# A change to a kernel

A Trainium2 kernel in Tile for eight cores. Each change is traced through the code before it is run; then its result is given, and at the end why.

## The inputs

From the reference program:

~~~python
kernel_name = 'mk_vit_tower_cls_d1_tok_img512_r4_650008'
~~~

The reference program's inputs, by name, type and shape, before any split over the cores:

~~~text
x: bfloat16 [64, 3, 224, 224]
cls_tok: bfloat16 [1, 1, 128]
L0_tok_W_main: bfloat16 [64, 768]
L0_tok_b_main: bfloat16 [64]
L0_tok_W_sx: bfloat16 [16, 768]
L0_tok_b_sx: bfloat16 [16]
L0_tok_W_sy: bfloat16 [16, 768]
L0_tok_b_sy: bfloat16 [16]
L0_tok_ln_g: bfloat16 [128]
L0_tok_ln_b: bfloat16 [128]
L0_attn_w_qkv: bfloat16 [384, 128]
L0_attn_w_proj: bfloat16 [128, 128]
L0_attn_b_proj: bfloat16 [128]
L0_ffn_router_w: bfloat16 [64, 128]
L0_ffn_bias: bfloat16 [64]
L0_ffn_shared_w_gate: bfloat16 [2, 64, 128]
L0_ffn_shared_w_up: bfloat16 [2, 64, 128]
L0_ffn_shared_w_down: bfloat16 [2, 128, 64]
L0_ffn_w_gate: bfloat16 [64, 64, 128]
L0_ffn_w_up: bfloat16 [64, 64, 128]
L0_ffn_w_down: bfloat16 [64, 128, 64]
~~~

## The kernel

This version passes the check below.

~~~python
import numpy as np
import ml_dtypes
import concourse.bass as bass
from concourse import mybir
BF = mybir.dt.bfloat16
F16 = mybir.dt.float16
F32 = mybir.dt.float32
AF = mybir.ActivationFunctionType
ALU = mybir.AluOpType
AX = mybir.AxisListType
PSUM = bass.MemoryType.PSUM
T = 394
S = 197
CAP = 2364.0
DELTA = 4.0
GROUP = [list(range(8))]
TS = (0, 98, 197, 295)
RS = (0, 98, 197, 295)
def input_shard_spec():
    return {}
def _consts():
    I = np.eye(128, dtype=np.float32)
    C = I - 1.0 / 128
    M = [C.copy()] + [np.zeros((128, 128), np.float32) for _ in range(4)]
    for o in range(16):
        M[1][80 + o] = C[64 + o]
        M[2][64 + o] = C[80 + o]
        M[3][112 + o] = C[96 + o]
        M[4][96 + o] = C[112 + o]
    sel = np.zeros((128, 128), np.float32)
    for r in range(128):
        sel[r // 2, r] = 1.0
    cn = np.zeros((128, 2), np.float32)
    cn[0:98, 0] = 1.0
    cn[0:99, 1] = 1.0
    R = np.zeros((128, 128), np.float32)
    R[:80, :80] = I[:80, :80]
    R[64:80, 80:96] = np.eye(16)
    R[96:112, 96:112] = np.eye(16)
    R[96:112, 112:128] = np.eye(16)
    M.append(R @ C)
    h = np.concatenate(M + [I, sel, cn], 1).astype(np.float16)
    ones = np.full((128, 128), 1.0 / 128, np.float32)
    b = np.concatenate([I, ones, np.ones((128, 32), np.float32)], 1).astype(ml_dtypes.bfloat16)
    f = np.zeros((128, 4), np.float32)
    f[:, 0] = 1e-5
    f[16::32, 1] = 1.0
    w = np.zeros((8, 8), np.float16)
    for p in range(8):
        w[p, :p] = 1.0
    return h, b, f, w
def kernel(tc, ins, outs):
    nc = tc.nc
    out = outs[0]
    with (
        tc.tile_pool(name="cst", bufs=1) as cst,
        tc.tile_pool(name="img", bufs=2) as img,
        tc.tile_pool(name="wk", bufs=4) as wk,
        tc.tile_pool(name="st", bufs=4) as st,
        tc.tile_pool(name="moe", bufs=3) as mo,
        tc.tile_pool(name="a2p", bufs=8) as a2p,
        tc.tile_pool(name="xp", bufs=3) as xp,
        tc.tile_pool(name="pep", bufs=3) as pep,
        tc.tile_pool(name="pgu", bufs=2, space=PSUM) as pgu,
        tc.tile_pool(name="pfr", bufs=4, space=PSUM) as pfr,
    ):
        _body(tc, nc, ins, out, cst, img, wk, st, mo, a2p, xp, pep, pgu, pfr)
def _body(tc, nc, ins, out, cst, img, wk, st, mo, a2p, xp, pep, pgu, pfr):
    V, A, P, G = nc.vector, nc.scalar, nc.tensor, nc.gpsimd
    pid = nc.sync.partition_id()
    def D(name):
        return ins[name][:]
    ch, cb, cf, cw = _consts()
    h_sb = cst.tile([128, 1026], F16, name="h_sb")
    b_sb = cst.tile([128, 288], BF, name="b_sb")
    f_sb = cst.tile([128, 4], F32, name="f_sb")
    wp_sb = cst.tile([8, 2], F16, name="wp_sb")
    wn = cst.tile([128, 2048], BF, name="wn")
    V.memset(wn[64:128, 0:768], 0.0)
    V.memset(wn[:, 768:1024], 0.0)
    V.memset(wn[:, 1792:2048], 0.0)
    xt = {}
    def load_x(q):
        t = xp.tile([128, 14, 224], BF, name=f"xt{q}", tag="xt")
        for i in range(2):
            for c in range(3):
                src = ins["x"][bass.ds(pid * 2 + (16 * q + i), 1), c, :, :]
                nc.sync.dma_start(
                    out=t[64 * i + 16 * c : 64 * i + 16 * c + 16],
                    in_=src.rearrange("o (ph py) x -> py (o ph) x", py=16),
                )
        xt[q] = t
    load_x(0)
    f2 = "o c y x -> o (c y x)"
    A.dma_start(out=b_sb[:], in_=nc.inline_tensor(cb, name="cb")[:])
    A.dma_start(out=wn[0:64, 0:768], in_=D("L0_tok_W_main").rearrange(f2) if len(ins["L0_tok_W_main"].shape) == 4 else D("L0_tok_W_main"))
    A.dma_start(out=wn[64:80, 0:768], in_=D("L0_tok_W_sx"))
    sy = D("L0_tok_W_sy").rearrange("o (c y) -> o c y", c=3)
    wn3 = wn[:, 0:768].rearrange("o (c y) -> o c y", c=3)
    A.dma_start(out=wn3[96:112, :, 128:256], in_=sy[:, :, 0:128])
    A.dma_start(out=wn3[112:128, :, 0:128], in_=sy[:, :, 128:256])
    G.dma_start(out=h_sb[:], in_=nc.inline_tensor(ch, name="ch")[:])
    G.dma_start(out=f_sb[:], in_=nc.inline_tensor(cf, name="cf")[:])
    A.preload_act_table_set("natural_log_exp_and_others")
    cwd = nc.inline_tensor(cw, name="cw")
    V.memset(wp_sb[:, 1:2], 1.0)
    M = [h_sb[:, 128 * k : 128 * k + 128] for k in range(6)]
    id16, sel = h_sb[:, 768:896], h_sb[0:64, 896:1024]
    idb, onesD, ones32 = b_sb[:, 0:128], b_sb[:, 128:256], b_sb[:, 256:288]
    epsc, onec = f_sb[:, 0:1], f_sb[:, 1:2]
    vec = cst.tile([128, 8], BF, name="vec")
    vecf = cst.tile([128, 8], F32, name="vecf")
    def col(ap):
        return ap.unsqueeze(1)
    V.memset(vec[:], 0.0)
    G.dma_start(out=vec[0:64, 0:1], in_=col(D("L0_tok_b_main")))
    G.dma_start(out=vec[64:80, 0:1], in_=col(D("L0_tok_b_sx")))
    G.dma_start(out=vec[96:112, 0:1], in_=col(D("L0_tok_b_sy")))
    G.dma_start(out=vec[:, 1:2], in_=col(D("L0_tok_ln_g")))
    G.dma_start(out=vec[:, 2:3], in_=col(D("L0_tok_ln_b")))
    G.dma_start(out=vec[:, 3:4], in_=col(D("L0_attn_b_proj")))
    G.dma_start(out=vec[:, 4:5], in_=D("cls_tok").rearrange("a b d -> d (a b)"))
    V.tensor_copy(out=vecf[:], in_=vec[:])
    qkv_n = cst.tile([128, 3, 128], BF, name="qkv_n")
    G.dma_start(out=qkv_n[:], in_=D("L0_attn_w_qkv").rearrange("(t o) d -> o t d", t=3))
    pr_n = cst.tile([128, 128], BF, name="pr_n")
    G.dma_start(out=pr_n[:], in_=D("L0_attn_w_proj"))
    rw_n = cst.tile([64, 128], BF, name="rw_n")
    G.dma_start(out=rw_n[:], in_=D("L0_ffn_router_w"))
    rb = cst.tile([100, 64], BF, name="rb")
    G.dma_start(out=rb[:], in_=D("L0_ffn_bias").partition_broadcast(100))
    load_x(1)
    load_x(2)
    wn3g = cst.tile([128, 2, 4, 128], BF, name="wn3g")
    wn3d = cst.tile([128, 64, 8], BF, name="wn3d")
    for t, n in enumerate(("gate", "up")):
        src = D("L0_ffn_w_" + n).rearrange("e (c h k) d -> c e h k d", c=8, h=2)[bass.ds(pid, 1)]
        for h_ in range(2):
            nc.sync.dma_start(out=wn3g[h_::2, t].rearrange("e k d -> e (k d)"), in_=src[:, :, h_].rearrange("o e k d -> (o e) (k d)"))
    nc.sync.dma_start(out=wn3d[:], in_=D("L0_ffn_w_down").rearrange("e d (c f) -> c d e f", c=8)[bass.ds(pid, 1)].rearrange("o d e f -> (o d) e f"))
    sh_n = cst.tile([128, 3, 128], BF, name="sh_n")
    for t, n in enumerate(("gate", "up")):
        nc.sync.dma_start(out=sh_n[:, t], in_=D("L0_ffn_shared_w_" + n).rearrange("e f d -> (e f) d"))
    nc.sync.dma_start(out=sh_n[:, 2].rearrange("d (e f) -> d e f", e=2), in_=D("L0_ffn_shared_w_down").rearrange("e d f -> d e f"))
    load_x(3)
    nc.sync.dma_start(out=wp_sb[:, 0:1], in_=cwd[bass.ds(pid, 1), :].rearrange("o r -> r o"))
    bc = cst.tile([128, 1], F32, name="bc")
    vec16 = cst.tile([128, 1], F16, name="vec16")
    V.tensor_copy(out=vec16[:], in_=vec[:, 0:1])
    def bank(dt=F32):
        return pfr.tile([128, 512 if dt == F32 else 1024], dt, name="pb", tag="pb")
    def bank2():
        return pgu.tile([128, 2, 512], F32, name="p2", tag="p2")
    wt = cst.tile([128, 16, 128], BF, name="wt")
    V.memset(wt[:], 0.0)
    wtp = [bank(BF), bank(BF)]
    V.tensor_copy(out=wn[:, 1024:1792], in_=wn[:, 0:768])
    wnv = wn[:].rearrange("o (y x) -> o y x", x=16)
    for px in range(16):
        P.transpose(wtp[px // 8][:, 128 * (px % 8) : 128 * (px % 8) + 128], wnv[:, :, px], idb)
    for k in range(2):
        v = wtp[k][:].rearrange("p (x o) -> p x o", o=128)
        V.tensor_copy(out=wt[:, 8 * k : 8 * k + 8, 0:64], in_=v[:, :, 0:64])
        A.copy(out=wt[:, 8 * k : 8 * k + 8, 96:128], in_=v[:, :, 96:128])
        if k == 0:
            A.copy(out=wt[:, 8:16, 64:80], in_=v[:, :, 64:80])
        else:
            A.copy(out=wt[:, 0:8, 80:96], in_=v[:, :, 64:80])
    pb = bank()
    P.matmul(pb[:, 0:1], M[5], vec16[:], start=True, stop=True)
    V.tensor_copy(out=bc[:], in_=pb[:, 0:1])
    wq = cst.tile([128, 128], BF, name="wq")
    wkz = cst.tile([128, 2, 4, 2, 16], BF, name="wkz")
    wv = cst.tile([128, 128], BF, name="wv")
    wpr = cst.tile([128, 128], BF, name="wpr")
    rwT = cst.tile([128, 64], BF, name="rwT")
    rbf = cst.tile([100, 64], F32, name="rbf")
    G.memset(wkz[:], 0.0)
    pb = bank(BF)
    for t in range(3):
        P.transpose(pb[:, 128 * t : 128 * t + 128], qkv_n[:, t, :], idb)
    P.transpose(pb[:, 384:512], pr_n[:], idb)
    P.transpose(pb[:, 512:576], rw_n[:], idb[0:64, 0:64])
    V.tensor_copy(out=wq[:], in_=pb[:, 0:128])
    kv4 = pb[:, 128:256].rearrange("o (j r d) -> o j r d", j=4, r=2)
    for r in range(2):
        V.tensor_copy(out=wkz[:, r, :, r], in_=kv4[:, :, r])
    A.copy(out=wv[:], in_=pb[:, 256:384])
    A.copy(out=wpr[:], in_=pb[:, 384:512])
    V.tensor_copy(out=rwT[:], in_=pb[:, 512:576])
    G.tensor_copy(out=rbf[:], in_=rb[:])
    wmy = cst.tile([128, 12, 128], BF, name="wmy")
    wall = cst.tile([128, 8, 12, 128], BF, name="wall")
    wsh = cst.tile([128, 3, 128], BF, name="wsh")
    def moe_weights():
        pa, pb = bank(BF), bank(BF)
        for t in range(2):
            for k in range(4):
                P.transpose(pa[:, 128 * (4 * t + k) : 128 * (4 * t + k) + 128], wn3g[:, t, k, :], idb)
        wdf = wn3d[:].rearrange("d e f -> d (e f)")
        for k in range(4):
            P.transpose(pb[:, 128 * k : 128 * k + 128], wdf[:, k::4], idb)
        for k in range(3):
            P.transpose(pb[:, 512 + 128 * k : 640 + 128 * k], sh_n[:, k, :], idb)
        V.tensor_copy(out=wmy[:, 0:8].rearrange("p b c -> p (b c)"), in_=pa[:])
        A.copy(out=wmy[:, 8:12].rearrange("p b c -> p (b c)"), in_=pb[:, 0:512])
        V.tensor_copy(out=wsh[:, 0:2].rearrange("p b c -> p (b c)"), in_=pb[:, 512:768])
        V.tensor_scalar(out=wsh[:, 2], in0=pb[:, 768:896], scalar1=0.5, scalar2=None, op0=ALU.mult)
        wf = wall[:].rearrange("p r b c -> p r (b c)")
        with tc.collective(replica_groups=GROUP, shared_outs=[wf], sems=1) as cc:
            (recv,) = cc.sems
            inc = cc.remote_dma_broadcast_einops(wf, wmy[:].rearrange("p b c -> p (b c)"), remote_sem=recv, repeat="R p f -> S p R f")
            cc.wait_inc(recv, inc, acquire=[wf])
    KP = 456
    qk = [cst.tile([128, 3, KP], F16, name=f"qk_{i}") for i in range(4)]
    v17 = [cst.tile([128, 4, 8, 17], F16, name=f"v17_{i}") for i in range(4)]
    hns = [cst.tile([128, KP], F16, name=f"hn_{i}") for i in range(4)]
    for i in range(4):
        G.memset(qk[i][:, :, T:KP], 0.0)
        G.memset(hns[i][:, T:KP], 0.0)
        G.memset(v17[i][:, :, :, 16:17], 1.0)
    ztot = cst.tile([128, 4, 2, 16], F32, name="ztot")
    zer = cst.tile([64, T], F16, name="zer")
    G.memset(zer[:], 0.0)
    onesr = h_sb[0:100, 1024:1026]
    allc = [cst.tile([8, 64], F16, name=f"allc{q}") for q in range(4)]
    KT = ((0, 128), (128, 69))
    def rstd_of(sq, n):
        pv = bank()
        P.matmul(pv[:, 0:n], onesD, sq, start=True, stop=True)
        ln = img.tile([128, T], F32, name="ln", tag="ln")
        A.activation(out=ln[:, 0:n], in_=pv[:, 0:n], func=AF.Ln, bias=epsc)
        rs = wk.tile([128, T], F16, name="rs", tag="rs")
        A.activation(out=rs[:, 0:n], in_=ln[:, 0:n], func=AF.Exp, scale=-0.5)
        return rs
    def center(src, dt, act=False):
        pc = bank()
        P.matmul(pc[:, 0:T], M[0], src, start=True, stop=True)
        hc = wk.tile([128, T], dt, name="hc", tag="hc" if dt == F16 else "hc32")
        V.tensor_copy(out=hc[:], in_=pc[:, 0:T])
        sq = wk.tile([128, T], BF, name="sq", tag="sq")
        if act:
            A.activation(out=sq[:], in_=pc[:, 0:T], func=AF.Square)
        else:
            G.tensor_tensor(out=sq[:], in0=hc[:], in1=hc[:], op=ALU.mult)
        return hc, sq
    res = {}
    exps = []
    def after_exps(ins):
        dep = mybir.DependencyInfo(mybir.DependencyClass.NoSync, mybir.DependencyReason.DATA)
        tc.add_manual_dep(ins.ins, exps[-1].ins.name, dep, reason="table set")
    def front(q):
        x = xt[q]
        pf = bank2()
        for px in range(16):
            for i in range(2):
                P.matmul(
                    pf[:, i, 0:196].rearrange("p (a b) -> p a b", a=14),
                    wt[64 * i : 64 * i + 48, px, :],
                    x[64 * i : 64 * i + 48, :, px::16],
                    start=px == 0,
                    stop=px == 15,
                    tile_position=(64 * i, 0),
                )
        fs = wk.tile([128, 2, 14, 14], F16, name="fs", tag="fs")
        V.tensor_copy(out=fs[:].rearrange("p i a b -> p i (a b)"), in_=pf[:, :, 0:196])
        yield 3.5
        pt = bank()
        ptv = pt[:, 0:392].rearrange("p (i a b) -> p i a b", i=2, a=14)
        for i in range(2):
            P.matmul(ptv[:, i], M[0], fs[:, i], start=True, stop=False)
            P.matmul(ptv[:, i, :, 0:13], M[1], fs[:, i, :, 1:14], start=False, stop=False)
            P.matmul(ptv[:, i, :, 1:14], M[2], fs[:, i, :, 0:13], start=False, stop=False)
            P.matmul(ptv[:, i, 0:13, :], M[3], fs[:, i, 1:14, :], start=False, stop=False)
            P.matmul(ptv[:, i, 1:14, :], M[4], fs[:, i, 0:13, :], start=False, stop=True)
        t0 = wk.tile([128, 392], F16, name="t0", tag="t0")
        V.tensor_scalar(out=t0[:], in0=pt[:, 0:392], scalar1=bc[:], scalar2=None, op0=ALU.add)
        sq = wk.tile([128, T], BF, name="sq", tag="sq")
        if q < 2:
            A.activation(out=sq[:, 0:392], in_=pt[:, 0:392], func=AF.Square, bias=bc[:])
        else:
            G.tensor_tensor(out=sq[:, 0:392], in0=t0[:], in1=t0[:], op=ALU.mult)
        yield 4.0
        rs = rstd_of(sq[:, 0:392], 392)
        t1 = wk.tile([128, 2, 196], F16, name="t1", tag="t1")
        V.tensor_tensor(out=t1[:].rearrange("p i n -> p (i n)"), in0=t0[:], in1=rs[:, 0:392], op=ALU.mult)
        h = wk.tile([128, 2, S], F16, name="h", tag="h")
        V.tensor_scalar(out=h[:, :, 1:S], in0=t1[:], scalar1=vecf[:, 1:2], scalar2=vecf[:, 2:3], op0=ALU.mult, op1=ALU.add)
        V.tensor_copy(out=h[:, :, 0], in_=vecf[:, 4:5].to_broadcast([128, 2]))
        hf = h[:].rearrange("p i n -> p (i n)")
        yield 2.3
        hn = hns[q]
        hc, sq = center(hf, F16, q < 2)
        yield 2.3
        rs = rstd_of(sq[:], T)
        V.tensor_tensor(out=hn[:, 0:T], in0=hc[:], in1=rs[:], op=ALU.mult)
        yield 2.2
        pa, pb = bank2(), bank2()
        P.matmul(pa[:, 0, 0:T], wq[:], hn[:, 0:T], start=True, stop=True)
        for r in range(2):
            P.matmul((pa[:, 1], pb[:, 0])[r][:, 0:T], wkz[:, r].rearrange("p j a d -> p (j a d)"), hn[:, 0:T], start=True, stop=True)
        for c in range(4):
            o = S * (c // 2) + 128 * (c % 2)
            P.matmul(pb[:, 1, 128 * c : 128 * c + 128], hn[:, o : o + 128], wv[:], start=True, stop=True)
        V.tensor_copy(out=qk[q][:, 0:2, 0:T], in_=pa[:, :, 0:T])
        V.tensor_copy(out=qk[q][:, 2, 0:T], in_=pb[:, 0, 0:T])
        V.tensor_copy(out=v17[q][:, :, :, 0:16], in_=pb[:, 1].rearrange("p (c h d) -> p c h d", c=4, d=16))
        yield 2.8
        ot = wk.tile([128, 2, 2, 8, 16], F16, name="ot", tag="ot")
        pes = [None, None]
        def scores(i, kt):
            k0, n = KT[kt]
            if kt == 0:
                pes[i] = pep.tile([128, 2, 8, 198], BF, name="pe", tag="pe")
            pe = pes[i]
            for jj in range(2):
                ps = bank2()
                for r in range(2):
                    for b in range(2):
                        j = 2 * jj + b
                        rw = slice(32 * j, 32 * j + 32)
                        P.matmul(ps[:, b, 198 * r : 198 * r + 198], qk[q][rw, 1 + r, S * i + k0 : S * i + k0 + 128], qk[q][rw, 0, S * i : S * i + 198], start=True, stop=True, tile_position=(32 * j, 0))
                A.activation(out=pe[0:n, kt, 4 * jj : 4 * jj + 4].rearrange("p (b r) s -> p b (r s)", b=2), in_=ps[0:n, :, 0:396], func=AF.Exp, scale=0.25)
        def outer(i):
            pe = pes[i]
            po = bank()
            for h_ in range(8):
                for qt in range(2):
                    o0 = 136 * qt + 17 * h_
                    for kt, (k0, n) in enumerate(KT):
                        P.matmul(po[:, o0 : o0 + 17], pe[0:n, kt, h_, 70 * qt : 70 * qt + 128], v17[q][0:n, 2 * i + kt, h_, :], start=kt == 0, stop=kt == 1)
            pov = po[:, 0:272].rearrange("p (c d) -> p c d", d=17)
            V.tensor_copy(out=ztot[:, q, i], in_=pov[:, :, 16])
            rz = wk.tile([128, 16], F32, name="rz", tag="rz")
            V.reciprocal(out=rz[:], in_=ztot[:, q, i])
            V.tensor_tensor(out=ot[:, i].rearrange("p t h d -> p (t h) d"), in0=pov[:, :, 0:16], in1=rz[:].unsqueeze(2).to_broadcast([128, 16, 16]), op=ALU.mult)
        scores(0, 0)
        yield 1.5
        scores(0, 1)
        yield 1.5
        scores(1, 0)
        yield 0.8
        outer(0)
        yield 0.8
        scores(1, 1)
        yield 2.0
        outer(1)
        yield 2.0
        pq = bank(F16)
        for i in range(2):
            for qt in (1, 0):
                c = 198 * i + 70 * qt
                P.transpose(pq[:, c : c + 128], ot[:, i, qt].rearrange("p h d -> p (h d)"), id16)
        o16 = wk.tile([128, 2, S], F16, name="o16", tag="o16")
        A.copy(out=o16[:], in_=pq[:, 0:396].rearrange("p (i s) -> p i s", i=2)[:, :, 0:S])
        yield 1.2
        pp = bank()
        P.matmul(pp[:, 0:T], wpr[:], o16[:].rearrange("p i s -> p (i s)"), start=True, stop=True)
        h2 = st.tile([128, T], F16, name="h2", tag="h2")
        V.scalar_tensor_tensor(out=h2[:], in0=pp[:, 0:T], scalar=vecf[:, 3:4], in1=hf, op0=ALU.add, op1=ALU.add)
        yield 1.0
        y = st.tile([128, T + 2], F16, name="y", tag="y")
        G.memset(y[:, T : T + 2], 0.0)
        hc, sq = center(h2[:], F32)
        yield 2.3
        rs = rstd_of(sq[:], T)
        V.tensor_tensor(out=y[:, 0:T], in0=hc[:], in1=rs[:], op=ALU.mult)
        yield 2.3
        pr = bank()
        for t in range(4):
            P.matmul(pr[0:100, 64 * t : 64 * t + 64], y[:, RS[t] : RS[t] + 100], rwT[:], start=True, stop=True)
        lg = wk.tile([100, 4, 64], F32, name="lg", tag="lg")
        V.tensor_tensor(out=lg[:], in0=pr[0:100, 0:256].rearrange("p (t e) -> p t e", t=4), in1=rbf[:].unsqueeze(1).to_broadcast([100, 4, 64]), op=ALU.add)
        m8 = wk.tile([100, 4, 8], F32, name="m8", tag="m8")
        for t in range(4):
            V.max(out=m8[:, t], in_=lg[:, t])
        gm = wk.tile([100, 2, 4, 64], F16, name="gm", tag="gm")
        em = wk.tile([100, 4, 64], F32, name="em", tag="em")
        G.tensor_tensor(out=em[:], in0=lg[:], in1=m8[:, :, 0:1].to_broadcast([100, 4, 64]), op=ALU.subtract)
        exps.append(A.activation(out=em[:], in_=em[:], func=AF.Exp))
        V.tensor_tensor(out=gm[:, 1], in0=lg[:], in1=m8[:, :, 5:6].to_broadcast([100, 4, 64]), op=ALU.is_ge)
        yield 2.5
        pc = bank()
        for t in range(4):
            P.matmul(pc[0:1, 0:64], onesr[:, t % 2 : t % 2 + 1], gm[:, 1, t], start=t == 0, stop=t == 3)
        cnt = wk.tile([1, 64], F16, name="cnt", tag="cnt")
        V.tensor_copy(out=cnt[:], in_=pc[0:1, 0:64])
        with tc.collective(replica_groups=GROUP, shared_outs=[allc[q][:]], sems=1) as cc:
            (recv,) = cc.sems
            inc = cc.remote_dma_broadcast_einops(allc[q][:], cnt[:], remote_sem=recv, repeat="R p f -> S (R p) f")
            cc.wait_inc(recv, inc, acquire=[allc[q][:]])
        yield "tail"
        den = wk.tile([100, 3, 4], F32, name="den", tag="den")
        V.tensor_reduce(out=den[:, 0], in_=em[:], axis=AX.X, op=ALU.add)
        G.tensor_tensor(out=em[:], in0=em[:], in1=gm[:, 1], op=ALU.mult)
        V.tensor_reduce(out=den[:, 1], in_=em[:], axis=AX.X, op=ALU.add)
        V.scalar_tensor_tensor(out=den[:, 1], in0=den[:, 0], scalar=1e-9, in1=den[:, 1], op0=ALU.mult, op1=ALU.add)
        V.reciprocal(out=den[:, 2], in_=den[:, 1])
        G.tensor_tensor(out=gm[:, 0], in0=em[:], in1=den[:, 2].unsqueeze(2).to_broadcast([100, 4, 64]), op=ALU.mult)
        yield 2.0
        pg = bank(F16)
        pgv = pg[0:64, 0:800].rearrange("p (s i n) -> p s i n", s=2, i=2)
        for s in (1, 0):
            for t in range(4):
                n = 98 + 2 * (t % 2)
                P.transpose(pgv[:, s, t // 2, 98 * (t % 2) : 98 * (t % 2) + n], gm[0:n, s, t, :], id16[0:n, 0:n])
        rk = img.tile([64, T], F32, name="rk", tag="rk")
        V.tensor_tensor_scan(out=rk[:, 0:S], data0=pgv[:, 1, 0, 0:S], data1=zer[:, 0:S], initial=0.0, op0=ALU.add, op1=ALU.add)
        V.tensor_tensor_scan(out=rk[:, S:T], data0=pgv[:, 1, 1, 0:S], data1=zer[:, 0:S], initial=rk[:, S - 1 : S], op0=ALU.add, op1=ALU.add)
        yield 2.0
        po = bank()
        for p in range(q + 1):
            P.matmul(po[0:64, 0:1], allc[p][:], wp_sb[:, 0:1] if p == q else wp_sb[:, 1:2], start=p == 0, stop=p == q)
        lim = wk.tile([64, 1], F32, name="lim", tag="lim")
        V.tensor_scalar(out=lim[:], in0=po[0:64, 0:1], scalar1=-1.0, scalar2=CAP, op0=ALU.mult, op1=ALU.add)
        gk = wk.tile([64, T], F16, name="gk", tag="gk")
        V.scalar_tensor_tensor(out=gk[:].rearrange("p (i n) -> p i n", i=2), in0=rk[:].rearrange("p (i n) -> p i n", i=2), scalar=lim[:], in1=pgv[:, 0, :, 0:S], op0=ALU.is_le, op1=ALU.mult)
        pgb = bank()
        P.matmul(pgb[:, 0:T], sel, gk[:], start=True, stop=True)
        gB = st.tile([128, T], BF, name="gB", tag="gB")
        V.tensor_copy(out=gB[:], in_=pgb[:, 0:T])
        res[q] = (h2, y, gB)
    obuf = cst.tile([99, 4, 4, 128], BF, name="obuf")
    ogat = [cst.tile([128, 8, 512], BF, name=f"ogat{i}") for i in range(2)]
    accs = {}
    def moe_up(q, k):
        h2, y, gB = res[q]
        ws = [wsh[:, t] for t in range(3)] if k == 0 else [wall[:, (k - 1) // 4, 4 * t + (k - 1) % 4] for t in range(3)]
        if k % 3 < 2:
            p2 = bank2()
            pG, pU = p2[:, 0], p2[:, 1]
        else:
            pG, pU = bank(), bank()
        P.matmul(pG[:, 0:T], ws[0], y[:, 0:T], start=True, stop=True)
        P.matmul(pU[:, 0:T], ws[1], y[:, 0:T], start=True, stop=True)
        s = mo.tile([128, T], BF, name="s", tag="s")
        A.activation(out=s[:], in_=pG[:, 0:T], func=AF.Silu)
        a1 = (a2p if k == 0 else mo).tile([128, T], BF, name="a1", tag="a2" if k == 0 else "a1")
        V.tensor_tensor(out=a1[:], in0=s[:], in1=pU[:, 0:T], op=ALU.mult)
        a2 = a1
        if k > 0:
            a2 = a2p.tile([128, T], BF, name="a2", tag="a2")
            e = V if k % 3 == 2 else G
            e.tensor_tensor(out=a2[:], in0=a1[:], in1=gB[:], op=ALU.mult)
        return ws[2], a2
    def moe_down(q, k, wd, a2):
        if k == 0:
            accs[q] = bank()
        P.matmul(accs[q][:, 0:T], wd, a2[:], start=k == 0, stop=k == 32)
    def moe_out(q):
        h2 = res[q][0]
        acc = accs[q]
        oT = mo.tile([128, T], BF, name="oT", tag="oT")
        V.tensor_tensor(out=oT[:], in0=acc[:, 0:T], in1=h2[:], op=ALU.add)
        po = bank(BF)
        for t in range(4):
            P.transpose(po[0:99, 128 * t : 128 * t + 128], oT[:, TS[t] : TS[t] + 99], idb)
        ob = obuf[:, q].rearrange("p t d -> p (t d)")
        A.copy(out=ob, in_=po[0:99, 0:512])
        og = ogat[q % 2][0:99]
        with tc.collective(replica_groups=GROUP, shared_outs=[og], sems=1) as cc:
            (recv,) = cc.sems
            inc = cc.remote_dma_broadcast_einops(og, ob, remote_sem=recv, repeat="R p f -> S p R f")
            cc.wait_inc(recv, inc, acquire=[og])
        of = out[:, :, :].rearrange("b s d -> (b s) d")[q * 3152 : (q + 1) * 3152].rearrange("(r s) d -> s r d", r=8)
        for t in range(4):
            o = t % 2
            n = 98 if o == 0 else 99
            nc.sync.dma_start(out=of[TS[t] : TS[t] + n], in_=og[0:n, :, 128 * t : 128 * t + 128])
    fr = [front(q) for q in range(4)]
    vt = [DELTA * q for q in range(4)]
    tails = []
    manual = {mybir.EngineType.PE, mybir.EngineType.Activation}
    with tc.manual_schedule(engines=manual):
        live = set(range(4))
        prepared = False
        while live:
            if not prepared and min(vt[i] for i in live) >= 14.0:
                moe_weights()
                prepared = True
            q = min(live, key=lambda i: vt[i])
            d = next(fr[q])
            if d == "tail":
                live.discard(q)
            else:
                vt[q] += d
        def run_tail(q, n):
            for _ in range(n):
                next(fr[q], None)
        run_tail(0, 9)
        LAG = 5
        pend = []
        for q in range(4):
            for k in range(33):
                pend.append((q, k) + moe_up(q, k))
                if q < 3 and k in (6, 14, 22):
                    run_tail(q + 1, 1 if k < 22 else 9)
                if len(pend) > LAG:
                    e = pend.pop(0)
                    moe_down(*e)
                    if e[1] == 32:
                        moe_out(e[0])
        for e in pend:
            moe_down(*e)
        moe_out(3)
~~~

## The check

Each version is built for the chip and then run in the instruction-level simulator with its race detector on. The run must end, and the outputs must be finite and agree with the reference within bounds. A version can fail by a data race, a semaphore race, a deadlock, NaN or inf, wrong values, a read of memory that it has not written, or a refusal by the build. The simulator fills memory that was never written with NaN and refuses most reads of bytes that still belong to an earlier tile. Tile gives a tile its slot at its first write; tiles of one tag take their slots in the order in which the code first writes them, while other ready work may be reordered; a deadlock over slots is found when the kernel is built.

## Change 1, to the kernel above

~~~diff
--- before.py
+++ after.py
@@ -245,10 +245,7 @@
             G.tensor_tensor(out=sq[:], in0=hc[:], in1=hc[:], op=ALU.mult)
         return hc, sq
     res = {}
-    exps = []
-    def after_exps(ins):
-        dep = mybir.DependencyInfo(mybir.DependencyClass.NoSync, mybir.DependencyReason.DATA)
-        tc.add_manual_dep(ins.ins, exps[-1].ins.name, dep, reason="table set")
+    scored = [0]
     def front(q):
         x = xt[q]
         pf = bank2()
@@ -295,16 +292,15 @@
         rs = rstd_of(sq[:], T)
         V.tensor_tensor(out=hn[:, 0:T], in0=hc[:], in1=rs[:], op=ALU.mult)
         yield 2.2
-        pa, pb = bank2(), bank2()
-        P.matmul(pa[:, 0, 0:T], wq[:], hn[:, 0:T], start=True, stop=True)
-        for r in range(2):
-            P.matmul((pa[:, 1], pb[:, 0])[r][:, 0:T], wkz[:, r].rearrange("p j a d -> p (j a d)"), hn[:, 0:T], start=True, stop=True)
+        for t, w in enumerate((wq[:], wkz[:, 0], wkz[:, 1])):
+            pa = bank()
+            P.matmul(pa[:, 0:T], w if t == 0 else w.rearrange("p j a d -> p (j a d)"), hn[:, 0:T], start=True, stop=True)
+            V.tensor_copy(out=qk[q][:, t, 0:T], in_=pa[:, 0:T])
+        pb = bank()
         for c in range(4):
             o = S * (c // 2) + 128 * (c % 2)
-            P.matmul(pb[:, 1, 128 * c : 128 * c + 128], hn[:, o : o + 128], wv[:], start=True, stop=True)
-        V.tensor_copy(out=qk[q][:, 0:2, 0:T], in_=pa[:, :, 0:T])
-        V.tensor_copy(out=qk[q][:, 2, 0:T], in_=pb[:, 0, 0:T])
-        V.tensor_copy(out=v17[q][:, :, :, 0:16], in_=pb[:, 1].rearrange("p (c h d) -> p c h d", c=4, d=16))
+            P.matmul(pb[:, 128 * c : 128 * c + 128], hn[:, o : o + 128], wv[:], start=True, stop=True)
+        V.tensor_copy(out=v17[q][:, :, :, 0:16], in_=pb[:].rearrange("p (c h d) -> p c h d", c=4, d=16))
         yield 2.8
         ot = wk.tile([128, 2, 2, 8, 16], F16, name="ot", tag="ot")
         pes = [None, None]
@@ -343,6 +339,7 @@
         outer(0)
         yield 0.8
         scores(1, 1)
+        scored[0] += 2
         yield 2.0
         outer(1)
         yield 2.0
@@ -362,9 +359,13 @@
         y = st.tile([128, T + 2], F16, name="y", tag="y")
         G.memset(y[:, T : T + 2], 0.0)
         hc, sq = center(h2[:], F32)
-        yield 2.3
+        yield (2.3, "V3")
         rs = rstd_of(sq[:], T)
         V.tensor_tensor(out=y[:, 0:T], in0=hc[:], in1=rs[:], op=ALU.mult)
+        res[f"y{q}"] = y
+        res[f"h{q}"] = h2
+        gB = st.tile([128, T], BF, name="gB", tag="gB")
+        res[f"g{q}"] = gB
         yield 2.3
         pr = bank()
         for t in range(4):
@@ -376,10 +377,8 @@
             V.max(out=m8[:, t], in_=lg[:, t])
         gm = wk.tile([100, 2, 4, 64], F16, name="gm", tag="gm")
         em = wk.tile([100, 4, 64], F32, name="em", tag="em")
-        G.tensor_tensor(out=em[:], in0=lg[:], in1=m8[:, :, 0:1].to_broadcast([100, 4, 64]), op=ALU.subtract)
-        exps.append(A.activation(out=em[:], in_=em[:], func=AF.Exp))
         V.tensor_tensor(out=gm[:, 1], in0=lg[:], in1=m8[:, :, 5:6].to_broadcast([100, 4, 64]), op=ALU.is_ge)
-        yield 2.5
+        yield 1.5
         pc = bank()
         for t in range(4):
             P.matmul(pc[0:1, 0:64], onesr[:, t % 2 : t % 2 + 1], gm[:, 1, t], start=t == 0, stop=t == 3)
@@ -389,7 +388,9 @@
             (recv,) = cc.sems
             inc = cc.remote_dma_broadcast_einops(allc[q][:], cnt[:], remote_sem=recv, repeat="R p f -> S (R p) f")
             cc.wait_inc(recv, inc, acquire=[allc[q][:]])
-        yield "tail"
+        yield (2.0, "X")
+        G.tensor_tensor(out=em[:], in0=lg[:], in1=m8[:, :, 0:1].to_broadcast([100, 4, 64]), op=ALU.subtract)
+        A.activation(out=em[:], in_=em[:], func=AF.Exp)
         den = wk.tile([100, 3, 4], F32, name="den", tag="den")
         V.tensor_reduce(out=den[:, 0], in_=em[:], axis=AX.X, op=ALU.add)
         G.tensor_tensor(out=em[:], in0=em[:], in1=gm[:, 1], op=ALU.mult)
@@ -397,7 +398,7 @@
         V.scalar_tensor_tensor(out=den[:, 1], in0=den[:, 0], scalar=1e-9, in1=den[:, 1], op0=ALU.mult, op1=ALU.add)
         V.reciprocal(out=den[:, 2], in_=den[:, 1])
         G.tensor_tensor(out=gm[:, 0], in0=em[:], in1=den[:, 2].unsqueeze(2).to_broadcast([100, 4, 64]), op=ALU.mult)
-        yield 2.0
+        yield 3.0
         pg = bank(F16)
         pgv = pg[0:64, 0:800].rearrange("p (s i n) -> p s i n", s=2, i=2)
         for s in (1, 0):
@@ -415,16 +416,15 @@
         V.tensor_scalar(out=lim[:], in0=po[0:64, 0:1], scalar1=-1.0, scalar2=CAP, op0=ALU.mult, op1=ALU.add)
         gk = wk.tile([64, T], F16, name="gk", tag="gk")
         V.scalar_tensor_tensor(out=gk[:].rearrange("p (i n) -> p i n", i=2), in0=rk[:].rearrange("p (i n) -> p i n", i=2), scalar=lim[:], in1=pgv[:, 0, :, 0:S], op0=ALU.is_le, op1=ALU.mult)
+        yield 1.0
         pgb = bank()
         P.matmul(pgb[:, 0:T], sel, gk[:], start=True, stop=True)
-        gB = st.tile([128, T], BF, name="gB", tag="gB")
         V.tensor_copy(out=gB[:], in_=pgb[:, 0:T])
-        res[q] = (h2, y, gB)
     obuf = cst.tile([99, 4, 4, 128], BF, name="obuf")
     ogat = [cst.tile([128, 8, 512], BF, name=f"ogat{i}") for i in range(2)]
     accs = {}
     def moe_up(q, k):
-        h2, y, gB = res[q]
+        y, gB = res[f"y{q}"], res[f"g{q}"]
         ws = [wsh[:, t] for t in range(3)] if k == 0 else [wall[:, (k - 1) // 4, 4 * t + (k - 1) % 4] for t in range(3)]
         if k % 3 < 2:
             p2 = bank2()
@@ -448,7 +448,7 @@
             accs[q] = bank()
         P.matmul(accs[q][:, 0:T], wd, a2[:], start=k == 0, stop=k == 32)
     def moe_out(q):
-        h2 = res[q][0]
+        h2 = res[f"h{q}"]
         acc = accs[q]
         oT = mo.tile([128, T], BF, name="oT", tag="oT")
         V.tensor_tensor(out=oT[:], in0=acc[:, 0:T], in1=h2[:], op=ALU.add)
@@ -467,39 +467,68 @@
             o = t % 2
             n = 98 if o == 0 else 99
             nc.sync.dma_start(out=of[TS[t] : TS[t] + n], in_=og[0:n, :, 128 * t : 128 * t + 128])
-    fr = [front(q) for q in range(4)]
-    vt = [DELTA * q for q in range(4)]
-    tails = []
-    manual = {mybir.EngineType.PE, mybir.EngineType.Activation}
-    with tc.manual_schedule(engines=manual):
-        live = set(range(4))
-        prepared = False
-        while live:
-            if not prepared and min(vt[i] for i in live) >= 14.0:
-                moe_weights()
-                prepared = True
-            q = min(live, key=lambda i: vt[i])
-            d = next(fr[q])
-            if d == "tail":
-                live.discard(q)
-            else:
-                vt[q] += d
-        def run_tail(q, n):
-            for _ in range(n):
-                next(fr[q], None)
-        run_tail(0, 9)
-        LAG = 5
-        pend = []
+    LAG = 5
+    OUT_LAG = 5
+    step = [0]
+    def moe_all():
+        pend, outs_due = [], []
         for q in range(4):
             for k in range(33):
                 pend.append((q, k) + moe_up(q, k))
-                if q < 3 and k in (6, 14, 22):
-                    run_tail(q + 1, 1 if k < 22 else 9)
                 if len(pend) > LAG:
                     e = pend.pop(0)
                     moe_down(*e)
                     if e[1] == 32:
-                        moe_out(e[0])
+                        outs_due.append((step[0] + OUT_LAG, e[0]))
+                if outs_due and outs_due[0][0] <= step[0]:
+                    moe_out(outs_due.pop(0)[1])
+                step[0] += 1
+                yield 0.62
         for e in pend:
             moe_down(*e)
         moe_out(3)
+    fr = [front(q) for q in range(4)]
+    nxt = [None] * 4
+    vt = [DELTA * q for q in range(4)]
+    RESUME = {(1, "X"): 12, (2, "V3"): 12, (3, "V3"): 12, (2, "X"): 40, (3, "X"): 40}
+    manual = {mybir.EngineType.PE, mybir.EngineType.Activation}
+    with tc.manual_schedule(engines=manual):
+        live = set(range(4))
+        parked = {}
+        prepared = started = False
+        moe_gen, mvt = moe_all(), None
+        moe_live = True
+        while live or parked or moe_live:
+            if not prepared and (min(vt[i] for i in live) if live else 99) >= 14.0:
+                moe_weights()
+                prepared = True
+            if not started and scored[0] == 8 and 0 not in live:
+                started, mvt = True, max(vt[i] for i in live) if live else 0.0
+            for q in list(parked):
+                if step[0] >= parked[q]:
+                    del parked[q]
+                    live.add(q)
+                    vt[q] = mvt - 0.01 * (4 - q)
+            cand = [(vt[i], i) for i in live]
+            if started and moe_live:
+                cand.append((mvt, 4))
+            if not cand:
+                break
+            v, q = min(cand)
+            if q == 4:
+                d = next(moe_gen, None)
+                if d is None:
+                    moe_live = False
+                else:
+                    mvt += d
+                continue
+            d = next(fr[q], None)
+            if d is None:
+                live.discard(q)
+                continue
+            if isinstance(d, tuple):
+                d, nm = d
+                if (q, nm) in RESUME:
+                    live.discard(q)
+                    parked[q] = RESUME[(q, nm)]
+            vt[q] += d
~~~

### Trace

1. Hunks in order.
- `exps`/`after_exps` go; the counter list `scored` arrives.
- The q/k/v projections move from two `bank2()` tiles (tag `p2`, 2 slots of two banks) to four `bank()` tiles (tag `pb`, 4 slots of one bank).
- `scored[0] += 2` follows `scores(1, 1)`.
- The yield after the second `center` is named "V3". `res["y…"]`, `res["h…"]`, `res["g…"]` are set early, and `gB` is requested earlier.
- The `em` subtract and Exp move past the count broadcast; "tail" becomes `(2.0, "X")`.
- A yield now splits the gate broadcast, and `res[q]` goes.
- `moe_up` and `moe_out` read the new keys.
- The driver becomes one loop over fronts and the generator `moe_all`, with parking and a delayed `moe_out`.

2. Names. `after_exps` has no caller in the printed kernel, and `exps` was used only by the removed append and inside `after_exps`. `run_tail` and `tails` were used only in the removed driver. `moe_up` reads `res[f"y{q}"]` and `res[f"g{q}"]`; `moe_out` reads `res[f"h{q}"]`. All three are set in the segment after V3. Whether that segment runs early enough is left to step 5.

3. Projections. For t=0 the weight is `wq[:]`; t=1,2 take `wkz[:, 0]` and `wkz[:, 1]`, [128,4,2,16] flattened to 128. They land in `qk[q][:, t, 0:T]`, the old mapping (`pa[:,0]`, `pa[:,1]`, `pb[:,0]`). T=394 fp32 fits one 512-word bank, as the Trainium skill (PSUM) requires of one matmul output. The V tile has four 128-column writes covering all 512 columns, so the full `pb[:]` copy reads only written words. The largest slice of `hn` ends at 197+128+128=453, inside KP=456, whose end is memset. Each of the four matmuls there has start=True in columns of one bank and is a complete group, so clearing bits does not lose data. Each bank has its Vector reader in the same segment. Closed.

4. Driver up to the MoE start. Summed yields for q=0: `scores(1, 1)` is emitted at 21.7, V3's segment at 27.9, X's segment at 34, `em` at 36, `pg` at 39, `po` at 41, the final piece at 42. Front q is shifted by 4q. So q=2 parks at V3 after 35.9, q=1 at X after 38, and q=3 at V3 after 39.9. `scored` reaches 8 at 33.7. Front 0 has no RESUME entry and runs to StopIteration at 42, leaving `live`. Could the loop break with an empty `cand`? At the next top, `scored[0] == 8 and 0 not in live` holds, `live` is empty, and `mvt` becomes 0.0; `cand` holds (0.0, 4). `moe_weights()` ran at the 14.0 mark. While `mvt` is None, `step[0]` is 0, below every RESUME value, so `mvt - …` is never evaluated on None.

5. MoE steps. Step s emits `moe_up` of item s; item n is popped for `moe_down` at step n+5. At step 12 fronts 1, 2, 3 resume just below m.
- q=1: `em` at once, `pg` at m+2.97 (after 5 more steps), `po` at m+4.97, the `gB` write at m+5.97, about step 22. `moe_up(1, 0)` comes at step 33, so `gB` precedes it.
- q=2,3: the post-V3 segment runs at once, `pr` at m+2.28, X at m+3.78 (about step 19), then parked until 40. At 40: `em`, `pg` around step 45, `po` around 49, `gB` around 50. Their MoE items begin at steps 66 and 99.

Every `y`, `gB` and `h2` is therefore emitted as written before its first read. Closed.

6. Could held PSUM slots deadlock PE, whose order is manual? Tiles of tag `pb` kept across segments are only `accs[q]` and `pg`. Others, such as `pr`, `pc`, `pv` and `po`, have their readers in their own segment.
- `accs[0]` is first written at step 5, finished at step 37 and read in `moe_out(0)` at step 42; `accs[1]` is first written at step 38. Two are held over 38 to 42.
- `pg` of q=1 lives about steps 17 to 20, beside `accs[0]`: two held.
- `pg` of q=2 and q=3 are both written around step 45 and kept until their `po` segments after four further MoE steps. `accs[1]` is the third held; `accs[0]` was released by step 42.

Three are held with four slots.

7. In those four MoE steps at least one has `k % 3 == 2`, which calls `bank()` twice: three held plus two is five. Is that a cycle? `pG` takes the free slot. PE then waits for a slot for `pU`. The Silu on ACT is the only reader of `pG`; it needs no `pU` and is preceded on ACT only by earlier work. It releases `pG`, `pU` takes that slot, and the Vector multiply releases it. `po` for q=2 likewise takes the fourth slot, and its reader `lim` depends only on it. Then `gk` releases `pg`. The suspected cycle does not form; it costs a stall only.

8. Double accumulators at steps 38 to 42: two held plus `pG`/`pU` makes exactly four; `moe_out(0)` then requests a bank for its transposes only after its add has been emitted to read `accs[0]`. For q=1 and q=2 the outputs fall at steps 75 and 108, with no `pg` alive. Step 131 is the last; the flush pops five, then `moe_out(3)`. All four outputs are emitted once.

9. SBUF slots while parked. `sq` and `hc32` have 4 slots, and each front holds at most one. `lg`, `m8`, `gm` and `em` have one tile per front and 4 slots. `rk` has 2 slots: rk2 and rk3 live together, but rk0 and rk1 were last read by step 21. `h2`, `y` and `gB` have 4 slots for four fronts, so none is recycled. `pe` has 3 slots, and the score/outer timing is unchanged. The `a2` lag is still 5 with 8 slots. Pool sizes and tags do not grow in SBUF.

10. Collectives. The order in code is allc0 and wall (wall first), then allc1, allc2, allc3, out0 onwards, the same on every core since no branch depends on `pid`. `po` for front q reads `allc[0..q]`; for q=1 at about step 20 only allc0 and allc1, emitted already; for q=2,3 at step 49 all are emitted. `ogat` alternation and the acquires are untouched. The internals of `tc.collective` are not printed.

11. The moved Exp. `em` is written by GpSimd from `lg` and `m8`, all SBUF, which suits an engine without PSUM access. ACT then works in place before `den` reads it. Exp and Silu interleave; the Trainium skill (ScalarE) says the compiler back end places a table load before activations that need one, so the interleaving affects time only. Values are unchanged.

12. Weighing: no fault was found. The riskiest new access is the pair of `pg` banks held beside `accs[1]` around steps 45 to 49; it closes at `A.activation(out=s[:], in_=pG[:, 0:T], func=AF.Silu)`, which frees one bank without needing `pU`. The forecast is a pass, with remaining doubt over slots and the unseen collective builder.

Verdict before the run: it passes the check (chance of passing: 83 in 100).

### Result

The version passed the check.

## Why change 1 passed

A near version read memory that it had not written, or went out of bounds:

~~~text
concourse.bass_interp.WorkerFailure: Worker process crashed during simulation: 1 (exit code 1), 2 (exit code 1), 3 (exit code 1), 5 (exit code 1), 6 (exit code 1), 7 (exit code 1), 8 (exit code 1)
Worker 1 raised RuntimeError: Attempt to read data for sbuf tensor gB_1061 (id: 125) accessed memory that's uninitialized
(The other workers' errors are in this exception's `raised`, and on stderr.)
~~~

From that version to this one:

~~~diff
--- before.py
+++ after.py
@@ -503,5 +503,5 @@
                 moe_weights()
                 prepared = True
-            if not started and scored[0] == 8 and "y0" in res:
+            if not started and scored[0] == 8 and 0 not in live:
                 started, mvt = True, max(vt[i] for i in live) if live else 0.0
             for q in list(parked):
~~~

The easiest place to break was the gate `gB` of front 0. This change asks for `gB` in the segment after "V3" and publishes it with `res[f"g{q}"] = gB`, but its bytes come only in the last segment, `V.tensor_copy(out=gB[:], in_=pgb[:, 0:T])`. Finding the key therefore proves nothing about the data.

The line that keeps it right is `if not started and scored[0] == 8 and 0 not in live:`. Front 0 has no `RESUME` entry, so it leaves `live` only at StopIteration, after the segment at 42 has emitted the copy.

The near version asked for `"y0" in res`, true from front 0's segment at 30.2. `scored[0]` reaches 8 at 33.7, when `vt[3]` has become 35.7, so `mvt` starts at 35.7. `moe_up(0, 1)` then comes at 36.32 and multiplies by `gB[:]`, ahead of the copy at 42. The message "sbuf tensor gB_1061 … uninitialized" names the buffer, not the front; by the code only front 0's gate is read ahead of its write, since the other three still resume at step 12 in the near version and write theirs before their items. The rule is in the message and the code: a read emitted before its tile's first write finds bytes that this tile has not written, here unwritten ones.

Fronts 1 to 3 write `gB` near steps 22 and 50, before their items at 33, 66 and 99.

On a chip. No chip run of this version is shown, and a pass in the simulator leaves that open.

The trace in hindsight. The forecast was right. Step 4 decided it: front 0 runs to StopIteration at 42, and only then does `0 not in live` let the MoE begin; step 5 adds fronts 1 to 3. The recounted yields, resume points, bank counts and output steps (42, 75, 108) agree. Step 12 names the `pg` banks as the riskiest access, while the near run shows the start of the MoE to be the nearer break. The result settles the slot doubts of steps 6 to 8 for the build. Step 10 rested partly on the unprinted internals of `tc.collective`.

To carry over. When a change publishes a tile under a name before its bytes are written and a scheduling loop starts consumers on a condition, check that the condition implies the write has been emitted, not just that the name exists.
